# A change to a kernel

A Trainium2 kernel in raw Bass. Each change is traced through the code before it is run; then its result is given, and at the end why.

## The inputs

From the reference program:

~~~python
kernel_name = 'mk_gnn_preln_d4_gnn_r16_48b6d7'
~~~

The reference program's inputs, by name, type and shape:

~~~text
x: float32 [6250, 128]
src: int32 [106250]
dst: int32 [106250]
edge_weight: float32 [106250]
L0_gnn_reaction_features: float32 [3125, 128]
L0_gnn_W: float32 [2, 128, 128]
L0_gnn_att: float32 [2, 256]
L0_gnn_bias: float32 [2, 128]
L0_gnn_gamma: float32 [2, 128]
L0_gnn_beta: float32 [2, 128]
L1_gnn_mW1: float32 [256, 128]
L1_gnn_mb1: float32 [128]
L1_gnn_mW2: float32 [128, 128]
L1_gnn_mb2: float32 [128]
L1_gnn_uW1: float32 [256, 128]
L1_gnn_ub1: float32 [128]
L1_gnn_uW2: float32 [128, 128]
L1_gnn_ub2: float32 [128]
L2_gnn_W_src: float32 [128, 128]
L2_gnn_b_src: float32 [128]
L2_gnn_W_dst: float32 [128, 128]
L2_gnn_b_dst: float32 [128]
L2_gnn_W1a: float32 [128, 128]
L2_gnn_W1b: float32 [128, 128]
L2_gnn_b1: float32 [128]
L2_gnn_W2: float32 [128, 128]
L2_gnn_b2: float32 [128]
L2_gnn_W3: float32 [128, 128]
L2_gnn_b3: float32 [128]
L2_gnn_ln_g: float32 [128]
L2_gnn_ln_b: float32 [128]
L2_gnn_Wg1a: float32 [128, 128]
L2_gnn_Wg1b: float32 [128, 128]
L2_gnn_bg1: float32 [128]
L2_gnn_Wg2: float32 [128, 1]
L2_gnn_bg2: float32 [1]
L2_gnn_W_out: float32 [128, 128]
L2_gnn_b_out: float32 [128]
L3_gnn_W1: float32 [128, 128]
L3_gnn_a_src1: float32 [4, 32]
L3_gnn_a_dst1: float32 [4, 32]
L3_gnn_b1: float32 [128]
L3_gnn_W2: float32 [128, 128]
L3_gnn_a_src2: float32 [4, 32]
L3_gnn_a_dst2: float32 [4, 32]
L3_gnn_b2: float32 [128]
~~~

## The kernel

This version passes the check below. Parts that the changes do not touch are left out, as marked.

~~~python
from contextlib import ExitStack
import numpy as np
import concourse.bass as bass
from concourse import mybir
F32 = mybir.dt.float32
I32 = mybir.dt.int32
BF16 = mybir.dt.bfloat16
ALU = mybir.AluOpType
ACT = mybir.ActivationFunctionType
AX = mybir.AxisListType
N = 6250
K = 106250
D = 128
RF = 3125
NB = 49
P0, C0 = 125, 850
TC = 10
NG = 232
NT = 4 * NG
U = 8
BIG = 1e30
TINY = 1e-37
EPS = 1e-5
TW = 132
GROUPS = [(b, min(4, NB - b)) for b in range(0, NB, 4)]
def build(nc, a, out):
    ctx = ExitStack()
    dram = lambda n, s, d=F32: nc.dram_tensor(n, s, d, kind="Internal").ap()
    sb = lambda n, s, d=F32: ctx.enter_context(nc.sbuf_tensor(n, s, d))
    sem = lambda n: ctx.enter_context(nc.semaphore(n))
    with ctx:
        recd = [dram(f"recd{o}", (128 * NT, 4)) for o in range(2)]
        tab = {w: dram(f"tab{w}", (NB * 128, w)) for w in (TW, 128, 256)}
# ... lines 34 to 38 left out
        REC = sb("REC", [128, 2, NT, 4])
        IDX = sb("IDX", [128, 3, NT], I32)
        NV = sb("NV", [128, NB, 12])
        WT = sb("WT", [128, 1400])
        WK = sb("WK", [128, 8704])
        ident = sb("ident", [128, 128])
        iof = sb("iof", [128, 128])
        STG = sb("STG", [128, 8, 4], I32)
        PS = ctx.enter_context(nc.psum_tensor("PS", [128, 8, 512], F32))
        BLK = REC[:, :, :, :].rearrange("p o (t k) f -> p o t (k f)", k=2)[:, :, :, 3].bitcast(I32)
        ENG = {"pe": nc.tensor, "dve": nc.vector, "act": nc.scalar, "pool": nc.gpsimd, "sp": nc.sync}
        prog = {k: [] for k in ENG}
# ... lines 51 to 64 stand in the diff
                    eng.drain().then_inc(bar.sem, 1)
                    eng.wait_ge(bar.sem, goal)
                prog[e].append(f)
        def chains(gens):
            lists = [list(g) for g in gens]
            lanes = [[] for _ in range(min(len(lists), 4))]
            for i, l in enumerate(lists):
                lanes[i % len(lanes)] += l
            for n in range(max(len(l) for l in lanes)):
                for i, l in enumerate(lanes):
                    if n >= len(l):
                        continue
                    e, fn = l[n]
                    cc, cd = chain_c[i], chain_d[i]
                    wc, wd = cc.at, cd.at
                    if e == "sp":
                        k = fn(None)
                        cd.at += 16 * k
                    else:
                        cc.at += 1
                    def f(eng, e=e, fn=fn, cc=cc, cd=cd, wc=wc, wd=wd):
                        if wc:
                            eng.wait_ge(cc.sem, wc)
                        if wd:
                            eng.wait_ge(cd.sem, wd)
                        if e == "sp":
                            fn(lambda o, i_: eng.dma_start(o, i_, allow_slow_non_contiguous=True).then_inc(cd.sem, 16))
                        else:
                            fn(eng).then_inc(cc.sem, 1)
                    prog[e].append(f)
# ... lines 95 to 132 left out
        CH = C0 // TC
# ... lines 134 to 136 left out
        for ch in range(CH):
            if o + W1C > caps[j]:
                o, j = 0, j + 1
            ob_at.append(flats[j][0:P0, o:o + W1C].bitcast(BF16))
            o += W1C
        b2 = B2
        srci = b2[0:P0, 0:850].bitcast(I32)
        dsti = b2[0:P0, 850:1700].bitcast(I32)
        lowi = b2[0:P0, 1700:2550].bitcast(I32)
        blki = b2[0:P0, 2550:3400].bitcast(I32)
        blkf = b2[0:P0, 3400:4250]
        posf = b2[0:P0, 4250:5100]
# ... lines 149 to 155 stand in the diff
        mask = WK[0:P0, 3500:3990]
        cnt = WK[0:P0, 4000:4049]
        cnti = WK[0:P0, 4050:4099].bitcast(I32)
        cnt2 = WK[0:P0, 4100:4149]
        base = [WK[0:P0, 4150 + 50 * i:4199 + 50 * i] for i in range(2)]
        one49 = WK[0:P0, 4300:4349]
        zer = WK[0:P0, 4350:4360]
        IN_ = [WK[0:P0, 4400 + 500 * i:4890 + 500 * i] for i in range(2)]
        LT = WK[0:P0, 5400:5464].bitcast(BF16)
        ON = WK[0:P0, 5500:5564].bitcast(BF16)
        dfl = REC[:, 0, :, :]
        first = [
# ... lines 168 to 173 left out
            op("pool", "affine", out=LT[:, 0:P0], in_=LT[:, 0:P0], compare_op=ALU.is_gt, fill=-1.0,
               base=0, pattern=[[1, P0]], channel_multiplier=-1),
# ... lines 176 to 180 left out
            op("dve", "memset", dfl[:, :, 0], -1.0),
            dmas([(recd[o].rearrange("(p t) f -> p (t f)", p=128), dfl.rearrange("p t f -> p (t f)"))
                  for o in range(2)]),
            dmas([(srci, a["src"].rearrange("(p t) -> p t", p=P0)),
                  (dsti, a["dst"].rearrange("(p t) -> p t", p=P0)),
                  (ew, a["edge_weight"].rearrange("(p t) -> p t", p=P0))]),
        ]
        chains([first])
# ... lines 189 to 196 stand in the diff
                op("dve", "tensor_copy", blkf, blki),
                op("dve", "tensor_copy", rec[:, :, 0], lowi),
                op("dve", "tensor_copy", rec[:, :, 1].bitcast(I32), oth),
# ... lines 200 to 206 stand in the diff
                    eng.tensor_tensor(
                        ob_at[ch].rearrange("p (b t) -> p b t", t=TC),
                        blkf[:, ch * TC:ch * TC + TC].unsqueeze(1).broadcast_to([P0, NB, TC]),
                        iof[0:P0, 0:NB].unsqueeze(2).broadcast_to([P0, NB, TC]),
                        ALU.is_equal).then_inc(c_ob.sem, 1)
            prog["dve"].append(f)
            def f(eng, a_ob=a_ob):
                for ch in range(CH):
                    eng.wait_ge(c_ob.sem, a_ob + ch + 1)
                    mm = eng.matmul(PS[0:P0, 0, 0:490], ON[:, 0:P0], ob_at[ch], start=(ch == 0), stop=(ch == CH - 1))
                mm.then_inc(c_mm.sem, 1)
# ... lines 218 to 224 stand in the diff
                op("dve", "tensor_copy", cnti, cnt2),
                op("dve", "tensor_scalar", cnti, cnti, 8, None, ALU.arith_shift_right),
                op("dve", "tensor_copy", cnt2, cnti),
                op("dve", "tensor_scalar", cnt2, cnt2, 256.0, None, ALU.mult),
# ... lines 229 to 235 stand in the diff
                    if ch >= 2:
                        eng.wait_ge(c_v.sem, a_v + ch - 1)
                    q = 2 * (ch % 2)
                    eng.matmul(PS[0:P0, q, 0:490], LT[:, 0:P0], ob_at[ch], start=True, stop=True)
                    eng.matmul(PS[0:P0, q + 1, 0:490], ON[:, 0:P0], ob_at[ch], start=True,
                               stop=True).then_inc(c_mm.sem, 1)
            prog["pe"].append(f)
            def f(eng, a_mm=a_mm, a_x=a_x):
                x = a_x
                for ch in range(CH):
                    q = 2 * (ch % 2)
                    bt = lambda v: v.rearrange("p (b t) -> p b t", t=TC)
                    eng.wait_ge(c_mm.sem, a_mm + ch + 1)
                    I_ = IN_[ch % 2]
                    eng.tensor_tensor_scan(I_, mask, PS[0:P0, q + 1, 0:490], 0.0, ALU.mult,
                                           ALU.add).then_inc(c_x.sem, 1)
                    eng.wait_ge(c_x.sem, x + 1)
                    eng.tensor_tensor(base[(ch + 1) % 2], base[ch % 2], bt(I_)[:, :, TC - 1],
                                      ALU.add).then_inc(c_x.sem, 1)
                    eng.tensor_tensor(V_[0], PS[0:P0, q, 0:490], I_, ALU.add).then_inc(c_x.sem, 1)
                    eng.wait_ge(c_x.sem, x + 3)
                    eng.tensor_tensor(bt(V_[1]), bt(V_[0]), base[ch % 2].unsqueeze(2).broadcast_to([P0, NB, TC]),
                                      ALU.add).then_inc(c_x.sem, 1)
                    eng.wait_ge(c_x.sem, x + 4)
                    eng.tensor_tensor(V_[2], V_[1], ob_at[ch], ALU.mult).then_inc(c_x.sem, 1)
                    eng.wait_ge(c_x.sem, x + 5)
                    eng.tensor_reduce(posf[:, ch * TC:ch * TC + TC], V_[2].rearrange("p (b t) -> p t b", t=TC),
                                      AX.X, ALU.add).then_inc(c_v.sem, 1)
                    x += 5
            prog["dve"].append(f)
# ... lines 266 to 272 stand in the diff
                op("dve", "tensor_scalar", posi, posi, 127, None, ALU.bitwise_and),
                op("dve", "tensor_copy", posf, posi),
                op("dve", "tensor_copy", sti, t1i),
# ... lines 276 to 291 stand in the diff
                op("dve", "tensor_copy", IDX[:, o, :], REC[:, o, :, 1].bitcast(I32)),
            ]
# ... lines 294 to 301 stand in the diff
                L = max(s_[0] for x in list_ for s_ in x)
                j0 = -(-(L + 8) // U) * U
                j1 = NG // U * U
                def f(eng, list_=list_, L=L, j0=j0, j1=j1):
                    def step(j, u):
                        for together in list_:
                            left = [(s_[0], s_[1], s_[2] if len(s_) > 2 else 0) for s_ in together
                                    if not isinstance(j, int) or 0 <= j - s_[0] < NG]
                            parts, turn_ = [], 0
                            while left or parts:
                                for s_ in [x for x in left if x[2] <= turn_]:
                                    left.remove(s_)
                                    parts.append(s_[1](eng, j - s_[0], (u - s_[0]) % U))
                                parts = [p for p in parts if p is not None and next(p, p) is not p]
                                turn_ += 1
                    for j in range(j0):
                        step(j, j % U)
                    with eng.Fori(j0 // U, j1 // U) as i:
                        for u in range(U):
                            step(i * U + u, u)
                    for j in range(j1, NG + L):
                        step(j, j % U)
                prog[e].append(f)
        P = {n: Count("p_" + n) for n in ("ix", "oh", "pt", "ot", "sv", "e", "ex", "r", "ag", "u", "x", "m",
                                          "zt", "h1", "p2", "h2", "p3", "z3", "mv", "th", "rs", "gf", "e1", "n1", "xr", "xt",
                                          "tm", "m1", "m2", "m3", "m4", "m5", "m6", "m7",
                                          "ns", "s2", "dd", "e2", "e3", "xa", "xb", "xc", "xd")}
        PG_ = [Count(f"p_g{r}") for r in range(8)]
        def blocks(eng, o, g):
            _, v = nc.values_load_multi_w_load_instructions(
                BLK[0:1, o, bass.ds(g * 2, 2)], engines=[eng.engine], min_val=0, max_val=NB - 1,
# ... lines 333 to 341 left out
        def wait(eng, n, at, g, ahead=1, k=1):
            if isinstance(g, int) and g + ahead <= 0:
                return
            eng.wait_ge(P[n].sem, (g + ahead) * k + at[n])
        def gather(idx, table, G, at, atg, last, n=4):
            def numbers(eng, g, r):
                wait(eng, last, at, g, -n)
                if isinstance(g, int):
                    if g >= n:
                        eng.wait_ge(PG_[r % n].sem, atg[r % n] + 64 * (g // n))
                else:
                    eng.wait_ge(PG_[r % n].sem, (g - r % n) * (64 // n) + atg[r % n])
                wait(eng, "gf", at, g, 0)
                eng.tensor_copy(STG[:, r % n, :], IDX[:, idx, sl(None, g)]).then_inc(P["gf"].sem, 1)
            def rows(eng, g, r):
                if isinstance(g, int):
                    wait(eng, last, at, g, 1 - n)
                    wait(eng, "gf", at, g, 1)
                for k in range(4):
                    eng.indirect_dma_start(
                        out=G[:, r % n, k, :], out_offset=None, in_=table,
                        in_offset=bass.IndirectOffsetOnAxis(ap=STG[:, r % n, k:k + 1], axis=0)
                    ).then_inc(PG_[r % n].sem, 16)
            return [(0, numbers), (1, rows)]
        def gathered(eng, g, r, atg, n=4):
            if isinstance(g, int):
                eng.wait_ge(PG_[r % n].sem, atg[r % n] + 64 * (g // n + 1))
            else:
                eng.wait_ge(PG_[r % n].sem, (g - r % n) * (64 // n) + (64 + atg[r % n]))
        def sl(t, g, n=4):
            return slice(g * n, g * n + n) if isinstance(g, int) else bass.ds(g * n, n)
        def low(o, g):
            return REC[:, o, sl(None, g), 0].unsqueeze(2).broadcast_to([128, 4, 128])
        io4 = iof[:, :].unsqueeze(1).broadcast_to([128, 4, 128])
        def onehot(o, OH, cmp, at, free):
            def fn(eng, g, r):
                if free:
                    wait(eng, free, at, g, -7)
                eng.tensor_tensor(OH[:, r, :, :], io4, low(o, g), cmp).then_inc(P["oh"].sem, 1)
            return fn
        def pe_t(OH, at, bank):
            def fn(eng, g, r):
                wait(eng, "oh", at, g)
                wait(eng, "ot", at, g, -len(bank) + 1)
                for k in range(4):
                    t = eng.transpose(PS[:, bank[r % len(bank)], 128 * k:128 * k + 128], OH[:, r, k, :], ident[:, :])
# ... lines 388 to 395 left out
        def pe_sv(o, OT, SELF, W, SV, at, free, nbuf):
            def fn(eng, g, r):
# ... lines 398 to 400 left out
                for k in range(4):
                    mm = eng.matmul(SV(r, k), OT[:, r % 2, 128 * k:128 * k + 128],
                                    SELF[:, bass.ds(v[k // 2] * W, W)], start=True, stop=True)
                mm.then_inc(P["sv"].sem, 1)
            return fn
        def pe_ag(OH, R, W, AG, at, nbuf):
            def fn(eng, g, r):
                wait(eng, "r", at, g)
                wait(eng, "x", at, g, -nbuf + 1, 2)
                for k in range(4):
                    mm = eng.matmul(AG(r, k // 2), OH[:, r, k, :], R[:, r % 2, k, 0:W], start=k % 2 == 0,
                                    stop=k % 2 == 1)
                mm.then_inc(P["ag"].sem, 1)
            return fn
        def dve_u(o, W, AG, at):
            accf = ACC[:, :, :].rearrange("p b d -> p (b d)")
            def fn(eng, g, r):
                v = blocks(eng, o, g)
                wait(eng, "ag", at, g)
                for k in range(2):
                    d = accf[:, bass.ds(v[k] * 133, W)]
# ... lines 422 to 435 left out
        def softmax_pass(o, Hn, spare, weights):
            areas = [[WK[:, 0:7900], 0]] + [[v, 0] for v in spare]
            def room(*shape):
                n = int(np.prod(shape))
                area = next(x for x in areas if x[1] + n <= x[0].shape[1])
                v = area[0][:, area[1]:area[1] + n]
                area[1] += n
                names = "abcd"[:len(shape)]
                return v.rearrange("p (" + " ".join(names) + ") -> p " + " ".join(names),
                                   **{names[i]: shape[i] for i in range(1, len(shape))})
            Q = 4 * Hn
            HW = 33 if Hn == 4 else 129
            WR = Hn * HW + (1 if weights else 0)
            G = room(8, 4, TW)
            OH = room(8, 4, 128)
            VA = room(NT)
# ... lines 452 to 458 stand in the diff
            OLD = room(2, 3 * Hn)
            T2, L2 = (room(2, 2 * Hn) for _ in range(2))
            SM = room(4, 2 * Hn)
            DD = room(4, 6 * Hn)
            EX = room(8, 6 * Hn)
            EW, NBIG = room(2, 4), room(1)
            NSB = room(2, 2 * 2 * Hn).bitcast(BF16)
            SPB = room(NB * 2 * Hn).bitcast(BF16)
            at, atg = begin()
# ... lines 468 to 472 left out
            kh = lambda v: v.rearrange("p (k h) -> p k h", h=Hn)
            XC = 2 if Hn == 4 else 1
            TF = SELF.rearrange("p (b c) -> p b c", c=2 * Hn)[:, :, 0:Hn]
            TP = SPB.rearrange("p (b c h) -> p b c h", c=4, h=Hn)
            TR = XR[:, 0, :, :].rearrange("p q n -> p (q n)")[:, 0:NB * Hn].rearrange("p (b h) -> p b h", h=Hn)
            chains([[op("dve", "memset", NBIG, -BIG),
                     op("dve", "tensor_scalar", VA, REC[:, o, :, 0], 0.0, None, ALU.is_ge),
                     op("dve", "tensor_copy", TP[:, :, 0, :], TF),
                     op("dve", "tensor_tensor", TR, TF, TP[:, :, 0, :], ALU.subtract),
                     op("dve", "tensor_copy", TP[:, :, 1, :], TR),
# ... lines 483 to 507 stand in the diff
                    k, h = q // Hn, q % Hn
                    c = (k // 2 * Hn + h) * 2 + k % 2
                    if Hn == 1 and q == 0:
                        wait(eng, "tm", at, g, -1)
                        c0 = 4 * (r % 2)
                    if Hn == 4 and q % 8 == 0:
                        wait(eng, "tm", at, g * 2 + q // 8, -1)
                        c0 = 0
                    c += c0
                    t = eng.transpose(PS[:, c // 4, 128 * (c % 4):128 * (c % 4) + 128], XR[:, r % XN, q, :],
# ... lines 518 to 522 left out
            def d_m(eng, g, r):
# ... lines 524 to 535 left out
                for k in range(2):
                    m = SELF[:, bass.ds(v[k] * (2 * Hn) + Hn, Hn)]
# ... lines 538 to 540 left out
                    eng.tensor_copy(OLD[:, k, 0:Hn], SELF[:, bass.ds(v[k] * (2 * Hn), Hn)])
# ... lines 542 to 546 left out
                eng.tensor_tensor(OLD[:, :, 2 * Hn:3 * Hn], OLD[:, :, Hn:2 * Hn], kh(TM), ALU.max)\
# ... lines 548 to 550 left out
                eng.tensor_tensor(t2(T2), t2(OLD)[:, :, 1:3, :],
                                  OLD[:, :, 0:Hn].unsqueeze(2).broadcast_to([128, 2, 2, Hn]), ALU.add)\
# ... lines 553 to 559 left out
                eng.tensor_tensor(kh(DD[:, r % 4, Q:6 * Hn]), L2[:, :, 0:Hn], L2[:, :, Hn:2 * Hn], ALU.subtract)
                yield
                wait(eng, "m6", at, g)
                eng.tensor_tensor(kh(RES), L2[:, :, Hn:2 * Hn], nb[:, :, 0, :], ALU.subtract)\
# ... lines 564 to 566 left out
                eng.tensor_copy(nb[:, :, 1, :], kh(RES)).then_inc(P["mv"].sem, 1)
                yield
                wait(eng, "mv", at, g)
                eng.tensor_tensor(nb[:, :, 2, :], kh(RES), nb[:, :, 1, :], ALU.subtract).then_inc(P["ns"].sem, 1)
            def p_s2(eng, g, r):
# ... lines 572 to 574 left out
                for k in range(4):
                    eng.matmul(S2_[:, 6 * Hn * k:6 * Hn * k + 3 * Hn], OT[:, r % 4, 128 * k:128 * k + 128],
                               SPB[:, bass.ds(v[k // 2] * (4 * Hn), 3 * Hn)], start=True, stop=True)
# ... lines 578 to 582 left out
            def d_dd(eng, g, r):
# ... lines 584 to 590 left out
                eng.tensor_tensor(kh(E), G[:, r, :, 128:128 + Hn], SM[:, :, 0:Hn], ALU.add)\
# ... lines 592 to 595 left out
                yield
                wait(eng, "e2", at, g)
                eng.tensor_tensor(kh(E), kh(LR), SM[:, :, Hn:2 * Hn], ALU.subtract).then_inc(P["e3"].sem, 1)
                yield
                wait(eng, "e3", at, g)
                eng.tensor_tensor(kh(DD[:, r % 4, 0:Q]), kh(E),
                                  VA[:, sl(None, g)].unsqueeze(2).broadcast_to([128, 4, Hn]), ALU.mult)\
                   .then_inc(P["p2"].sem, 1)
# ... lines 604 to 609 stand in the diff
                ex = kh(EX[:, r, 0:Q])
                if Hn == 4:
                    R4 = R[:, q, :, 0:132].rearrange("p k (h c) -> p k h c", c=33)
                    eng.tensor_copy(R4[:, :, :, 32], ex)
                    yield
                    eng.tensor_tensor(R4[:, :, :, 0:32], G[:, r, :, 0:128].rearrange("p k (h c) -> p k h c", c=32),
                                      ex.unsqueeze(3).broadcast_to([128, 4, 4, 32]), ALU.mult)\
                       .then_inc(P["r"].sem, 1)
                    return
                w = REC[:, o, sl(None, g), 2]
                eng.tensor_tensor(EW[:, q, :], EX[:, r, 0:Q], w, ALU.mult).then_inc(P["p3"].sem, 1)
                eng.tensor_copy(R[:, q, :, 128], EX[:, r, 0:Q])
                eng.scalar_tensor_tensor(R[:, q, :, 129], w, -1.0, w, ALU.mult, ALU.max)
                yield
                wait(eng, "p3", at, g)
                eng.tensor_tensor(R[:, q, :, 0:128], G[:, r, :, 0:128],
                                  EW[:, q, :].unsqueeze(2).broadcast_to([128, 4, 128]), ALU.mult)\
                   .then_inc(P["r"].sem, 1)
            def p_ag(eng, g, r):
                wait(eng, "r", at, g)
                wait(eng, "xb", at, g, -1)
                for k in range(4):
                    mm = eng.matmul(AG(r, k // 2), OH[:, r, k, :], R[:, r % 2, k, 0:WR], start=k % 2 == 0,
                                    stop=k % 2 == 1)
                mm.then_inc(P["ag"].sem, 1)
            def d_u(eng, g, r):
                v = blocks(eng, o, g)
                wait(eng, "ag", at, g)
                for k in range(2):
                    wait(eng, "xa" if k else "xb", at, g, k)
                    d = accf[:, bass.ds(v[k] * 133, Hn * HW)]
                    f = EX[:, r, Q + k * Hn:Q + k * Hn + Hn]
                    if Hn == 4:
                        d4 = d.rearrange("p (h c) -> p h c", c=33)
                        eng.tensor_tensor(d4, d4, f.unsqueeze(2).broadcast_to([128, 4, 33]), ALU.mult)\
# ... lines 645 to 649 left out
                        continue
                    i = eng.scalar_tensor_tensor(d, d, f, AG(r, k)[:, 0:129], ALU.mult, ALU.add)
                    if weights == 2:
                        b = nvf[:, bass.ds(v[k] * 12 + 6, 1)]
                        i = eng.tensor_tensor(b, b, AG(r, k)[:, 129:130], ALU.add)
                    i.then_inc(P["xb" if k else "xa"].sem, 1)
                    yield
            def a_ot(eng, g, r):
                wait(eng, "pt", at, g)
# ... lines 659 to 666 stand in the diff
            end({"gf": 1, "oh": 1, "pt": 1, "ot": 1, "e1": 1, "e2": 1, "e3": 1, "n1": 1, "xr": 1, "xt": XC,
                 "tm": XC, "mv": 1, "m1": 1, "m2": 1, "m3": 1, "m4": 1, "m5": 1, "m6": 1, "m7": 1, "ns": 1, "s2": 1,
                 "dd": 1, "p2": 1, "ex": 1, "p3": 1 if weights else 0, "r": 1, "ag": 1, "xa": 1, "xb": 1,
                 "xc": 1 if Hn == 4 else 0, "xd": 1 if Hn == 4 else 0}, 8)
            barrier()
        def attention_pass(o, idx, kind):
            wk[0] = 0
            Hn = 4 if kind == "gat" else 1
            KS = {"a1": 2, "a2": 1, "gat": 8}[kind]
            WR = {"a1": 130, "a2": 129, "gat": 132}[kind]
            G = work(4, 4, TW)
            OH = work(8, 4, 128)
            OT = work(2, 512)
            R = work(2, 4, 133)
# ... lines 681 to 684 left out
            EX = work(4, 4, Hn)
            at, atg = begin()
# ... lines 687 to 690 left out
            def d_e(eng, g, r):
                gathered(eng, g, r, atg)
                wait(eng, "sv", at, g)
                wait(eng, "ex", at, g, -1)
# ... lines 695 to 697 left out
                es = G[:, r % 4, :, 128:128 + Hn]
                t, s = G[:, r % 4, :, 128:129], G[:, r % 4, :, 129:130]
                a0 = es if kind != "a2" else t
                eng.tensor_tensor(E[:, q, :, :], a0, svv(r, 0, Hn), ALU.add).then_inc(n0.sem, 1)
                eng.tensor_scalar(VA[:, q, :], REC[:, o, sl(None, g), 0], 0.0, None, ALU.is_ge).then_inc(n0.sem, 1)
# ... lines 703 to 709 left out
                eng.tensor_tensor(DD[:, q, :, :], E[:, q, :, :], VA[:, q, :].unsqueeze(2).broadcast_to([128, 4, Hn]),
                                  ALU.mult).then_inc(P["p2"].sem, 1)
            def a_ex(eng, g, r):
                wait(eng, "p2", at, g)
                wait(eng, "r", at, g, -3)
                eng.activation(EX[:, r % 4, :, :], DD[:, r % 2, :, :], ACT.Exp).then_inc(P["ex"].sem, 1)
            def d_r(eng, g, r):
                wait(eng, "ex", at, g)
                wait(eng, "ag", at, g, -1)
                q = r % 2
                if kind == "gat":
                    eng.tensor_copy(R[:, q, :, 128:132], EX[:, r % 4, :, :])
                    eng.tensor_tensor(
                        R[:, q, :, 0:128].rearrange("p k (h c) -> p k h c", c=32),
                        G[:, r % 4, :, 0:128].rearrange("p k (h c) -> p k h c", c=32),
                        EX[:, r % 4, :, :].unsqueeze(3).broadcast_to([128, 4, 4, 32]), ALU.mult).then_inc(P["r"].sem, 1)
                    return
                w2 = REC[:, o, sl(None, g), 2]
                if kind == "a1":
                    eng.tensor_copy(R[:, q, :, 128:129], EX[:, r % 4, :, :])
                eng.scalar_tensor_tensor(R[:, q, :, WR - 1], w2, -1.0, w2, ALU.mult, ALU.max)
                eng.tensor_tensor(LR[:, q, :, 0], EX[:, r % 4, :, 0], w2, ALU.mult).then_inc(P["p3"].sem, 1)
                wait(eng, "p3", at, g)
                eng.tensor_tensor(R[:, q, :, 0:128], G[:, r % 4, :, 0:128],
                                  LR[:, q, :, 0:1].broadcast_to([128, 4, 128]), ALU.mult).then_inc(P["r"].sem, 1)
            run_pipeline({
                "pool": gather(idx, tab[TW], G, at, atg, "r"),
                "dve": [(6, dve_u(o, WR, AG, at)), (4, d_r), (3, d_e), (0, onehot(o, OH, ALU.is_equal, at, "ag"))],
                "act": [(3, a_ex), (1, act_ot(OT, at, [0, 1]))],
                "pe": [(5, pe_ag(OH, R, WR, AG, at, 2)), (2, pe_sv(o, OT, SELF, KS, SV, at, "p2", 2)),
                       (1, pe_t(OH, at, [0, 1]))],
            })
            end({"gf": 1, "oh": 1, "pt": 1, "ot": 1, "sv": 1, "e": 4, "p2": 1, "ex": 1, "r": 1, "ag": 1, "x": 2,
                 "p3": 0 if kind == "gat" else 1})
            barrier()
        def l1_pass():
            wk[0] = 0
            G = work(4, 4, 128)
            OH = work(8, 4, 128)
            OT = work(2, 512)
            R = work(2, 4, 133)
            Z = B2[:, 6400:7424].rearrange("p (a b) -> p a b", b=512)
            at, atg = begin()
# ... lines 753 to 755 left out
            def d_z(eng, g, r):
                gathered(eng, g, r, atg)
                wait(eng, "sv", at, g)
                wait(eng, "r", at, g, -1)
                eng.tensor_tensor(Z[:, r % 2, :], PS[:, 2 + r % 2, :], G[:, r % 4, :, :].rearrange("p k d -> p (k d)"),
                                  ALU.add).then_inc(P["e"].sem, 1)
            def a_r(eng, g, r):
                wait(eng, "e", at, g)
                wait(eng, "ag", at, g, -1)
                eng.activation(R[:, r % 2, :, 0:128], Z[:, r % 2, :].rearrange("p (k d) -> p k d", d=128),
                               ACT.Relu).then_inc(P["r"].sem, 1)
            chains([[op("dve", "memset", R[:, :, :, 128], 1.0)]])
            barrier()
            run_pipeline({
                "pool": gather(0, tab[128], G, at, atg, "e"),
                "dve": [(5, dve_u(0, 129, AG, at)), (3, d_z), (0, onehot(0, OH, ALU.is_equal, at, "ag"))],
                "act": [(3, a_r), (1, act_ot(OT, at, [0, 1]))],
                "pe": [(4, pe_ag(OH, R, 129, AG, at, 2)), (2, pe_sv(0, OT, SELF, 128, SV, at, "e", 2)),
                       (1, pe_t(OH, at, [0, 1]))],
            })
            end({"gf": 1, "oh": 1, "pt": 1, "ot": 1, "sv": 1, "e": 1, "r": 1, "ag": 1, "x": 2})
            barrier()
        def l2_pass(W2, W3, Wg2, b2c, b3b, bg2h):
            wk[0] = 0
            OH = work(8, 4, 128)
            OT = work(2, 512)
            R = work(2, 4, 133)
# ... lines 783 to 789 left out
            G = hf[:, 0:4096].rearrange("p (r k d) -> p r k d", r=4, k=4)
# ... lines 791 to 793 left out
            at, atg = begin()
# ... lines 795 to 800 left out
            def d_z(eng, g, r):
                gathered(eng, g, r, atg)
                wait(eng, "sv", at, g)
                wait(eng, "zt", at, g, -1)
                eng.tensor_tensor(Z[:, r % 2, :], svf, G[:, r % 4, :, :].rearrange("p k d -> p (k d)"),
# ... lines 806 to 822 left out
            def a_h2(eng, g, r):
                wait(eng, "p2", at, g)
                wait(eng, "p3", at, g, 0)
                eng.activation(H2, PS[:, 5, :], ACT.Gelu, bias=b2c).then_inc(P["h2"].sem, 1)
# ... lines 827 to 834 left out
            def a_th(eng, g, r):
                wait(eng, "p3", at, g)
                wait(eng, "r", at, g, -1)
                eng.activation(TH[:, r % 2, :], GL, ACT.Tanh, bias=bg2h, scale=0.5).then_inc(P["th"].sem, 1)
            def d_z3(eng, g, r):
# ... lines 840 to 843 left out
                eng.tensor_tensor(Z3[:, q, :].rearrange("p (k d) -> p k d", d=128),
                                  PS[:, 5, :].rearrange("p (k d) -> p k d", d=128),
                                  b3b.unsqueeze(1).broadcast_to([128, 4, 128]), ALU.add).then_inc(P["z3"].sem, 1)
# ... lines 847 to 862 left out
            def d_r(eng, g, r):
                q = r % 2
                wait(eng, "rs", at, g)
                wait(eng, "ag", at, g, -1)
                eng.tensor_copy(R[:, q, :, 128], GT[:, q, :])
                eng.tensor_tensor(GW[:, q, :], GT[:, q, :], RS[:, q, :], ALU.mult).then_inc(P["ix"].sem, 1)
                wait(eng, "ix", at, g)
                for k in range(4):
                    i = eng.tensor_scalar(R[:, q, k, 0:128], Z3[:, q, 128 * k:128 * k + 128], MV[:, q, k, 0:1],
                                          GW[:, q, k:k + 1], ALU.subtract, ALU.mult)
                i.then_inc(P["r"].sem, 1)
            chains([[op("dve", "memset", PW, -0.5)]])
            barrier()
            run_pipeline({
                "pool": [(6, q_rs)] + gather(0, tab[256], G, at, atg, "e"),
                "dve": [(9, dve_u(0, 129, AG, at)), (3, d_z), (6, d_z3), (7, d_r),
                        (0, onehot(0, OH, ALU.is_equal, at, "ag"))],
                "act": [(6, a_th), (5, a_h2), (4, a_h1), (1, act_ot(OT, at, [0]))],
                "pe": [(6, p_3), (1, pe_t(OH, at, [0])), (8, pe_ag(OH, R, 129, AG, at, 1)), (5, p_2), (4, p_zt),
                       (2, pe_sv(0, OT, SELF, 256, SV, at, "e", 1))],
            })
            end({"gf": 1, "oh": 1, "pt": 1, "ot": 1, "sv": 1, "e": 1, "zt": 1, "h1": 1, "p2": 1, "h2": 1, "p3": 1,
                 "th": 1, "z3": 1, "m": 2, "mv": 1, "rs": 1, "ix": 1, "r": 1, "ag": 1, "x": 2})
            barrier()
        def bcast(v, n):
            return row(v).broadcast_to([128, n])
# ... lines 889 to 902 left out
        def norm_relu():
            return stats(X) + [
                op("dve", "stt", NMN, MVN[:, :, 0], -1.0, RSN, ALU.mult, ALU.mult),
                many("act", [("act", (H[:, b, :], X[:, b, :], ACT.Relu),
                              {"bias": NMN[:, b:b + 1], "scale": RSN[:, b:b + 1]}) for b in range(NB)]),
# ... lines 908 to 922 left out
                                  {"start": j == 0, "stop": j == len(terms) - 1}))
            return many("pe", calls)
        def prod(lane, n, W):
            return PS[:, 2 * lane:2 * lane + 2, :].rearrange("p b (q c) -> p (b q) c", c=256)[:, 0:n, 0:W]
        def lanes(make):
            chains([make(i % 4, b0, n) for i, (b0, n) in enumerate(GROUPS)])
            barrier()
        def rep(v, n):
# ... lines 931 to 941 stand in the diff
            att = WT[:, 130:132]
            bia, gam, bet = (WT[:, 140 + 128 * i:268 + 128 * i] for i in range(3))
            WTt = lane_buf(0, 0)[:, 0:128]
            RFt = ACC[:, 0:25, 0:128]
            steps = [
                dmas([(Wc[:, 0:128], a["L0_gnn_W"][l]),
                      (att, a["L0_gnn_att"][l].rearrange("(c p) -> p c", p=128)),
                      (bia, bcast(a["L0_gnn_bias"][l], 128)),
# ... lines 950 to 961 left out
            chains([steps])
            barrier()
            def l0_nodes(i, b0, n):
                HT = lane_buf(i, 0)
                TS = WK[:, 2048 + 4 * TW * i:2048 + 4 * TW * (i + 1)].rearrange("p (b c) -> p b c", c=TW)
                out_ = turn(i, lambda b: H[:, b, :], b0, n, HT) + [
# ... lines 968 to 971 left out
                    dmas([(rows_of(tab[TW], b0, n, TW), TS[:, 0:n, :])]),
# ... lines 973 to 982 left out
            chains([[
                op("dve", "tensor_copy", SF[:, :, 0], NV[:, :, 4]),
                op("dve", "memset", SF[:, :, 1], -BIG),
                op("dve", "memset", flat(ACC[:, :, :]), 0.0),
            ]])
            barrier()
            softmax_pass(0, 1, [B2[:, 200:NB * 260]], 1 if l else 2)
            chains([[
# ... lines 991 to 1000 left out
                op("dve", "tensor_tensor", ACC[:, 0:25, 0:128], ACC[:, 0:25, 0:128],
                   S2[:, 0:25].unsqueeze(2).broadcast_to([128, 25, 128]), ALU.mult),
                op("dve", "tensor_copy", ACC[:, :, 128:130], NV[:, :, 4:6]),
                op("dve", "tensor_copy", B2[:, 0:NB], NV[:, :, 0]),
                dmas([(rows_of(tab[TW], 0, 25, TW), ACC[:, 0:25, 0:TW])]),
                op("dve", "memset", flat(ACC[:, :, :]), 0.0),
            ]])
            barrier()
            attention_pass(1, 2, "a2")
            A = ACC[:, :, 0:128]
            per = lambda v: v.unsqueeze(2).broadcast_to([128, NB, 128])
            chains([[
# ... lines 1013 to 1027 left out
            barrier()
# ... lines 1029 to 1032 left out
        chains([[
# ... lines 1034 to 1038 left out
        barrier()
        SQ = B2[:, 0:NB * 128].rearrange("p (b c) -> p b c", c=128)
        def l1_nodes(i, b0, n):
            HT, TS = lane_buf(i, 0), lane_buf(i, 1).rearrange("p (b c) -> p b c", c=128)
            return turn(i, lambda b: H[:, b, :], b0, n, HT) + [
# ... lines 1044 to 1046 left out
                dmas([(rows_of(tab[128], b0, n, 128), TS[:, 0:n, :])]),
# ... lines 1048 to 1050 left out
        def l1_after(i, b0, n):
            HT, HU, TS = lane_buf(i, 0), lane_buf(i, 1), lane_buf(i, 2).rearrange("p (b c) -> p b c", c=128)
            tb = lambda b: TS[:, b - b0, :]
            return turn(i, lambda b: ACC[:, b, 0:128], b0, n, HT) + [
                product(i, n, [(HT, w2)], 128),
                op("dve", "tensor_tensor", TS[:, 0:n, :], ACC[:, b0:b0 + n, 128:129].broadcast_to([128, n, 128]),
# ... lines 1057 to 1069 left out
        chains([norm_relu()])
        barrier()
# ... lines 1072 to 1082 left out
        steps = [
            dmas([(W2, g("W2")), (W3, g("W3")), (Wo, g("W_out")), (b3b, bcast(g("b3"), 128)),
                  (gb, bcast(g("ln_g"), 128)), (bb, bcast(g("ln_b"), 128)), (bob, bcast(g("b_out"), 128)),
                  (Wg2, g("Wg2")), (b2c, col(g("b2"))), (bg2, bcast(g("bg2"), 1)),
# ... lines 1087 to 1093 left out
        for i in range(2):
            second = WK[:, 256 + 256 * i:512 + 256 * i]
            steps += [
# ... lines 1097 to 1100 left out
                op("dve", "tensor_copy", tmp[2 + i], bsd[:, i:i + 1].broadcast_to([128, 128])),
# ... lines 1102 to 1104 left out
        steps.append(op("dve", "tensor_tensor", bsr[1], bsr[1], b1g, ALU.add))
        chains([steps])
        barrier()
        SB = B2[:, 0:NB * 256].rearrange("p (b c) -> p b c", c=256)
        def l2_nodes(i, b0, n):
            HT = WK[:, 2048 + 512 * i:2560 + 512 * i]
            TS = WK[:, 4096 + 960 * 0 + 1024 * i:5120 + 1024 * i].rearrange("p (b c) -> p b c", c=256)
            return turn(i, lambda b: H[:, b, :], b0, n, HT) + [
                product(i, n, [(HT, Wsd[0])], 256),
                op("dve", "tensor_tensor", TS[:, 0:n, :], prod(i, n, 256), rep(bsr[0], n), ALU.add),
                dmas([(rows_of(tab[256], b0, n, 256), TS[:, 0:n, :])]),
# ... lines 1116 to 1119 left out
        chains([[dmas([(xs, flat(X[:, :, :]))])]])
        barrier()
        l2_pass(W2, W3, Wg2, b2c, b3b, bg2)
        chains([[dmas([(flat(X[:, :, :]), xs)])]])
        barrier()
        def l2_after(i, b0, n):
            HT, TS, TU = (lane_buf(i, j) for j in range(3))
            TS, TU = (v.rearrange("p (b c) -> p b c", c=128) for v in (TS, TU))
            return [
                op("dve", "tensor_tensor", TS[:, 0:n, :], ACC[:, b0:b0 + n, 0:128], rep(gb, n), ALU.mult),
                op("dve", "tensor_tensor", TU[:, 0:n, :], ACC[:, b0:b0 + n, 128:129].broadcast_to([128, n, 128]),
# ... lines 1131 to 1138 left out
        chains([norm_relu()])
        barrier()
        HN = B2[:, 400:400 + NB * TW].rearrange("p (b c) -> p b c", c=TW)
        SF = B2[:, 0:NB * 8].rearrange("p (b c) -> p b c", c=8)
        for d in range(2):
# ... lines 1144 to 1149 left out
            steps = [
# ... lines 1151 to 1160 left out
            chains([steps])
            barrier()
# ... lines 1163 to 1170 left out
            chains([[
                dmas([(rows_of(tab[TW], 0, NB, TW), HN)] + ([(xs, flat(H[:, :, :]))] if d == 0 else [])),
            ]])
            barrier()
            Q1 = WK[:, 8000:8196].rearrange("p (b c) -> p b c", c=4)
            AH = ACC[:, :, 0:132].rearrange("p b (h c) -> p b h c", c=33)
            chains([[
# ... lines 1178 to 1180 left out
            barrier()
            softmax_pass(d, 4, [flat(H[:, :, :]), B2[:, 6900:NB * 260]], 0)
            chains([[
                op("dve", "recip", Q1, AH[:, :, :, 32]),
                op("dve", "tensor_scalar", Q1, Q1, 0.5, None, ALU.mult),
            ] + [op("dve", "tensor_tensor", AH[:, :, h, 0:32], AH[:, :, h, 0:32],
                    Q1[:, :, h:h + 1].broadcast_to([128, NB, 32]), ALU.mult) for h in range(4)] + [
# ... lines 1188 to 1191 left out
            barrier()
        chains([[dmas([(out[0:(NB - 1) * 128, :].rearrange("(b p) d -> p b d", p=128), X[:, 0:NB - 1, :]),
                       (out[(NB - 1) * 128:N, :], X[0:N - (NB - 1) * 128, NB - 1, :])])]])
        end_c, end_v = chain_d[0], chain_d[0].at
# ... lines 1196 to 1216 left out
~~~

## The check

Each version is built for the chip and then run in the instruction-level simulator with its race detector on. The run must end, and the outputs must be finite and agree with the reference within bounds. A version can fail by a data race, a semaphore race, a deadlock, NaN or inf, wrong values, a read of memory that it has not written, or a refusal by the build. The simulator fills memory that was never written with NaN and refuses most reads of bytes that still belong to an earlier tile. The race detector takes semaphore waits and drains, with what follows from them, as order. Queue order serves between TensorE's matmuls and transposes, except in the row-tile case below; on another engine it does not order a compute instruction's write after an earlier compute instruction's read, whatever the distance. It also counts as data races, when nothing orders them, two engines on one PSUM bank and 32-partition quadrant, reads included; two matmuls from different row tiles of one tiling mode into one bank and quadrant; and two Pool instructions in which different Q7 cores both read or both write the same 16 partitions, the cores being counted from each operand's start partition. A wait on an engine's compute instruction covers its earlier compute instructions. Most reads of SBUF or PSUM bytes last written under another tensor's name are refused, padding included.

## Change 1, to the kernel above

~~~diff
--- before.py
+++ after.py
@@ -51,14 +51,17 @@
         class Count:
             def __init__(self, name):
                 self.sem, self.at = sem(name), 0
-        bar = Count("bar")
+        bars = [Count("bar"), Count("bar4")]
         chain_c = [Count(f"ch{i}") for i in range(4)]
         chain_d = [Count(f"cd{i}") for i in range(4)]
-        def barrier():
-            bar.at += 5
+        def barrier(without=()):
+            bar = bars[len(without)]
+            bar.at += 5 - len(without)
             goal = bar.at
             for e in ENG:
-                def f(eng, goal=goal, e=e, landed=[(c.sem, c.at) for c in chain_d if c.at]):
+                if e in without:
+                    continue
+                def f(eng, bar=bar, goal=goal, e=e, landed=[(c.sem, c.at) for c in chain_d if c.at]):
                     if e == "sp":
                         for s_, v_ in landed:
                             eng.wait_ge(s_, v_)
@@ -149,7 +152,8 @@
         posi = b2[0:P0, 5100:5950].bitcast(I32)
         t1i = b2[0:P0, 5950:6800].bitcast(I32)
         sti = b2[0:P0, 6800:7650]
-        rec = b2[0:P0, 7650:7650 + 3400].rearrange("p (t f) -> p t f", f=4)
+        rec_ = [b2[0:P0, 7650:7650 + 3400].rearrange("p (t f) -> p t f", f=4), REC[0:P0, 1, 0:C0, :]]
+        posi_ = [posi, b2[0:P0, 11050:11900].bitcast(I32)]
         ew = WK[0:P0, 0:850]
         T_ = WK[0:P0, 1000:1490]
         V_ = [WK[0:P0, 1500 + 500 * i:1990 + 500 * i] for i in range(4)]
@@ -189,8 +193,9 @@
         barrier()
         c_ob, c_mm, c_v, c_w, c_x, c_y = (Count(n) for n in ("c_ob", "c_mm", "c_v", "c_w", "c_x", "c_y"))
         s_sc = Count("s_sc")
-        for o in range(2):
+        def rank(o, without):
             key, oth = (dsti, srci) if o == 0 else (srci, dsti)
+            rec, posi = rec_[o], posi_[o]
             chains([[
                 op("dve", "tensor_scalar", lowi, key, 127, None, ALU.bitwise_and),
                 op("dve", "tensor_scalar", blki, key, 7, None, ALU.arith_shift_right),
@@ -200,7 +205,7 @@
                 op("dve", "tensor_copy", rec[:, :, 2], ew),
                 op("dve", "tensor_copy", rec[:, :, 3].bitcast(I32), blki),
             ]])
-            barrier()
+            barrier(without)
             a_ob, a_mm, a_v = c_ob.at, c_mm.at, c_v.at
             def f(eng):
                 for ch in range(CH):
@@ -218,7 +223,7 @@
             prog["pe"].append(f)
             c_ob.at += CH
             c_mm.at += 1
-            barrier()
+            barrier(without)
             chains([[
                 op("dve", "reduce", cnt, PS[0:P0, 0, 0:490].rearrange("p (b t) -> p b t", t=TC), AX.X, ALU.add),
                 op("dve", "tensor_scalar", cnt2, cnt, 255.0, None, ALU.add),
@@ -229,7 +234,7 @@
                 op("dve", "scan", cnt, one49, cnt2, 0.0, ALU.mult, ALU.add),
                 op("dve", "tensor_tensor", base[0], cnt, cnt2, ALU.subtract),
             ]])
-            barrier()
+            barrier(without)
             a_mm, a_v, a_x = c_mm.at, c_v.at, c_x.at
             def f(eng, a_v=a_v):
                 for ch in range(CH):
@@ -266,7 +271,7 @@
             c_mm.at += CH
             c_v.at += CH
             c_x.at += 5 * CH
-            barrier()
+            barrier(without)
             chains([[
                 op("dve", "tensor_copy", posi, posf),
                 op("dve", "tensor_scalar", t1i, posi, 7, None, ALU.arith_shift_right),
@@ -276,16 +281,16 @@
                 op("dve", "stt", posf, posf, float(NT), sti, ALU.mult, ALU.add),
                 op("dve", "tensor_copy", posi, posf),
             ]])
-            barrier()
-            def f(eng, o=o, goal=s_sc.at + 16 * C0):
+        def scatter(o):
+            def f(eng, goal=s_sc.at + 16 * C0):
                 for t in range(C0):
                     eng.indirect_dma_start(
-                        out=recd[o], out_offset=bass.IndirectOffsetOnAxis(ap=posi[:, t:t + 1], axis=0),
-                        in_=rec[:, t, :], in_offset=None).then_inc(s_sc.sem, 16)
+                        out=recd[o], out_offset=bass.IndirectOffsetOnAxis(ap=posi_[o][:, t:t + 1], axis=0),
+                        in_=rec_[o][:, t, :], in_offset=None).then_inc(s_sc.sem, 16)
                 eng.wait_ge(s_sc.sem, goal)
             prog["pool"].append(f)
             s_sc.at += 16 * C0
-            barrier()
+        def ordered(o):
             steps = [
                 dmas([(REC[:, o, :, :].rearrange("p t f -> p (t f)"),
                        recd[o].rearrange("(p t) f -> p (t f)", p=128))]),
@@ -294,8 +299,13 @@
             if o == 1:
                 steps.append(op("dve", "tensor_scalar", IDX[:, 2, :], REC[:, 1, :, 1].bitcast(I32),
                                 RF - 1, None, ALU.min))
-            chains([steps])
-            barrier()
+            return steps
+        rank(0, ())
+        barrier()
+        scatter(0)
+        rank(1, ("pool",))
+        barrier()
+        scatter(1)
         def run_pipeline(stages):
             for e, list_ in stages.items():
                 list_ = [x if isinstance(x, list) else [x] for x in list_]
@@ -452,7 +462,7 @@
             XN = 2 if Hn == 4 else 4
             XR = room(XN, Q, 128)
             OT = room(4, 256).bitcast(BF16)
-            N1 = room(1 if Hn == 1 else 2, 512)
+            N1 = room(512)
             R = room(2, 4, 133)
             TM, E, LR, RES = (room(Q) for _ in range(4))
             TM, RES = TM[:, 0:2 * Hn], RES[:, 0:2 * Hn]
@@ -483,25 +493,18 @@
                      op("dve", "tensor_tensor", TP[:, :, 2, :], TR, TP[:, :, 1, :], ALU.subtract)]])
             barrier()
             def a_x(eng, g, r):
-                if Hn == 1:
-                    wait(eng, "oh", at, g)
-                    wait(eng, "xr", at, g, 0)
-                if Hn == 1:
-                    eng.activation(N1[:, 0, :], OH[:, r, :, :].rearrange("p k n -> p (k n)"), ACT.Identity, bias=NBIG,
-                                   scale=BIG).then_inc(P["n1"].sem, 1)
+                wait(eng, "oh", at, g)
+                wait(eng, "xr", at, g, 0)
+                eng.activation(N1, OH[:, r, :, :].rearrange("p k n -> p (k n)"), ACT.Identity, bias=NBIG,
+                               scale=BIG).then_inc(P["n1"].sem, 1)
                 gathered(eng, g, r, atg, 8)
                 wait(eng, "xt", at, g * XC, -XN * XC + XC)
                 wait(eng, "n1", at, g)
                 for q in range(Q):
                     k = q // Hn
-                    i = eng.activation(XR[:, r % XN, q, :], N1[:, r % 2 if Hn == 4 else 0, 128 * k:128 * k + 128], ACT.Identity,
+                    i = eng.activation(XR[:, r % XN, q, :], N1[:, 128 * k:128 * k + 128], ACT.Identity,
                                        bias=G[:, r, k, 128 + q % Hn:129 + q % Hn])
                 i.then_inc(P["xr"].sem, 1)
-            def q_n1(eng, g, r):
-                wait(eng, "oh", at, g)
-                wait(eng, "xr", at, g, -1)
-                eng.tensor_scalar(N1[:, r % 2, :], OH[:, r, :, :].rearrange("p k n -> p (k n)"), BIG, -BIG,
-                                  ALU.mult, ALU.add).then_inc(P["n1"].sem, 1)
             def p_xt(eng, g, r):
                 wait(eng, "xr", at, g)
                 for q in range(Q):
@@ -604,6 +607,13 @@
             def a_ex(eng, g, r):
                 wait(eng, "p2", at, g)
                 eng.activation(EX[:, r, :], DD[:, r % 4, :], ACT.Exp).then_inc(P["ex"].sem, 1)
+            def q_r(eng, g, r):
+                wait(eng, "ag", at, g, -1)
+                wait(eng, "ex", at, g)
+                R4 = R[:, r % 2, :, 0:132].rearrange("p k (h c) -> p k h c", c=33)
+                eng.tensor_tensor(R4[:, :, :, 0:32], G[:, r, :, 0:128].rearrange("p k (h c) -> p k h c", c=32),
+                                  kh(EX[:, r, 0:Q]).unsqueeze(3).broadcast_to([128, 4, 4, 32]), ALU.mult)
+                eng.tensor_copy(R4[:, :, :, 32], kh(EX[:, r, 0:Q])).then_inc(P["r"].sem, 1)
             def d_r(eng, g, r):
                 q = r % 2
                 wait(eng, "ex", at, g)
@@ -659,8 +669,8 @@
                 wait(eng, "s2", at, g, -3)
                 eng.activation(OT[:, r % 4, :], PS[:, 4, :], ACT.Copy).then_inc(P["ot"].sem, 1)
             run_pipeline({
-                "pool": gather(o, tab[TW], G, at, atg, "r", 8) + ([(1, q_n1)] if Hn == 4 else []),
-                "dve": [[(5, d_dd), (3, d_m), (8, d_u), (6, d_r, 2), (0, onehot(o, OH, ALU.is_equal, at, None), 4)]],
+                "pool": gather(o, tab[TW], G, at, atg, "r", 8) ,
+                "dve": [[(5, d_dd), (3, d_m), (8, d_u), (0, onehot(o, OH, ALU.is_equal, at, None), 1), (6, d_r, 1 if Hn == 1 else 0)]],
                 "act": [(1, a_x), (1, a_ot), (5, a_ex)],
                 "pe": [(1, pe_t(OH, at, [4])), (7, p_ag), (2, p_xt), (4, p_s2)],
             })
@@ -931,11 +941,13 @@
             return v.unsqueeze(1).broadcast_to([128, n, v.shape[1]])
         def rows_of(table, b0, n, w):
             return table[b0 * 128:(b0 + n) * 128, 0:w].rearrange("(b p) c -> p b c", p=128)
-        chains([[
+        chains([ordered(0) + [
             op("dve", "memset", X[:, NB - 1, :], 0.0),
             dmas([(X[:, b:b + 4, :], rows_of(a["x"], b, 4, 128)) for b in range(0, NB - 1, 4)] + [
                   (X[0:N - (NB - 1) * 128, NB - 1, :], a["x"][(NB - 1) * 128:N, :])]),
         ] + norm_relu()])
+        barrier()
+        chains([ordered(1)])
         barrier()
         for l in range(2):
             Wc = WT[:, 0:130]
~~~

### Trace

1. The hunks, in order.
 - `bars` adds semaphore "bar4". `barrier(without)` skips engines, with goal step `5 - len(without)`.
 - `rec_`: slot 1 is `REC[0:P0, 1, 0:C0, :]`. `posi_`: slot 1 is b2 11050:11900.
 - The loop over `o` becomes `rank(o, without)`, with four inner barriers.
 - `scatter(o)` holds the 850 indirect DMAs. `ordered(o)` returns the loads of REC and IDX.
 - New sequence: rank 0, barrier, scatter 0, rank 1 without pool, barrier, scatter 1.
 - `N1 = room(512)` for both head counts. ACT writes N1 in both, and `q_n1` goes.
 - `q_r` is added. The DVE list reorders onehot (turn 4 to 1) and `d_r` (turn 2 to 1 or 0).
 - `ordered(0)` joins the X chain, then barrier, `ordered(1)`, barrier.

2. Barrier counts. With `without=("pool",)`, `bars[1].at` goes 4, 8, 12, 16 over rank 1. Four engines each run `eng.drain().then_inc(bar.sem, 1)` and wait for the goal. `bar=bar` is bound as a default, so a late call cannot pick the other Count. Could an early increment meet a later goal? An engine reaches its second increment only after seeing 4, which needs all four. Pool may add to "bar" early after scatter 0, but that goal also needs the four others. Closed.

3. Rank 1 beside scatter 0. Pool reads `posi_[0]` (b2 5100:5950) and `rec_[0]` (7650:11050). Rank 1 writes lowi and blki (1700:3400), blkf and posf (3400:5100), t1i and sti (5950:7650), `posi_[1]` (11050:11900) and REC plane 1. None meets the Pool reads. `rec, posi = rec_[o], posi_[o]` is local, so the `posi` copies go to the new slot. The printed rank ops are on DVE and PE, so none waits behind Pool's scatter. B2 is used elsewhere up to NB*260 = 12740, so 11900 is inside.

4. Do the one-hot chunks `ob_at` lie in REC plane 1 or in the B2 tail? The definitions of `flats` and `caps` are left out. The chunks are 85 of 490 bf16, 245 words each. No printed line places them in either area.

5. REC plane 1 as scatter source. The default fill memsets `dfl`, plane 0, and both `recd` DMAs read it, so plane 1 is free. Rank 1 writes fields 0 to 3 of 850 records before the full barrier and scatter 1, so each row [125, 4] has been written.

6. Scatter 1 has no barrier behind it. The next emitted chain is `ordered(0) + [...] + norm_relu()`. Its DMA reads `recd[0]`; Pool waited for s_sc >= 13600 and joined a full barrier before that. It writes REC plane 0 and IDX, while scatter 1 reads plane 1 and b2 11050:11900 and writes `recd[1]`. X and H are not read by the scatter. Does `stats` use the B2 tail as scratch? Its lines, and the places of MVN, RSN and NMN, are left out; the printed lines show no clash. A Pool op in `stats` would merely queue behind the scatter.

7. `ordered(1)` comes after a full barrier, which Pool enters only past `wait_ge(s_sc.sem, goal)` = 27200. The overwrite of plane 1 is then ordered after the source reads, and `recd[1]` is complete. IDX plane 2 is made in the same list.

8. N1 on ACT for Hn = 4. NBIG is memset for both cases. ACT computes OH*1e30 - 1e30 in one fused operation: 0 at a hit, -1e30 elsewhere, as the Pool form did. Before writing, `wait(eng, "xr", at, g, 0)` asks for all of groups 0 to g-1, so the single buffer's readers have finished. At g = 0 the wait returns. `wait(eng, "n1", at, g)` orders the read of N1. Count "n1" still rises by one per group.

9. Does removing `q_n1` drop an order that Pool needed? `rows(j-1)` overwrites the G slot of group j-9. `numbers(j)`, issued just before, waits r >= j-8, so groups up to j-9 are done. DVE waited ex(j-9) before that r, and ACT's `a_x(j-9)` came before that ex. G stays protected.

10. Onehot at turn 1, `free` None. Step j writes OH slot j%8, last read by group j-8. At turn 0 the generator `d_u` of group j-8 runs its first part, with `wait(eng, "ag", at, g)`. `p_ag(j-8)` follows `pe_t` and `p_xt` of that group on PE, and `p_xt` waited for xr, which covers ACT's OH read. At turn 1 the wait has been issued. For j = 0 to 7 there is no earlier user; at j = 8 `d_u(0)` is active; in the loop, j from 16, it always is; at j = 231 `d_u(223)` is.

11. `d_r` at turn 0 for Hn = 4. It writes R slot (j-6)%2, last read by `p_ag(j-8)`. All four generators are only created at first, then advanced in list order: d_dd, d_m, d_u, d_r. So `d_u`'s ag wait precedes the R copy. At j = 6, 7 the slots are new; at j = 8 `d_u(0)` guards; at j = 237 `d_u(229)` does. For Hn = 1, `d_r` starts at turn 1, and the same wait, through r(j-8), also protects EW. The inc of r sits on the last R write.

12. Can the earlier wait on ex(j-6) close a cycle? `a_ex(j-6)` runs at ACT step j-1 after `a_x(j-2)` and `a_ot(j-2)`. These need oh(j-2), xt(j-4), pt(j-2), s2 to group j-6 and the gather of j-2. PE supplies them at steps j-2 and j-1, the latter's first item. PE's own waits go back to r(j-9), tm(j-5), ns(j-6): DVE steps at most j-2. p2(j-6) comes from DVE step j-1. Pool's `numbers(j-1)` needs r to group j-10. Nothing depends on DVE step j.

13. Space for Hn = 4. WK: G 4224, VA to 5152, OT to 6176, N1 to 6688, R to 7752, small buffers to 7881. OH 4096 goes in H and XR 4096 in the B2 spare of 5840. SM, DD, EX, NSB and SPB fit behind OH in H. R now fits WK below 7900. All operands start at partition 0. `q_r` is never listed, so it emits nothing.

14. Weighing. No step gives a fault. The riskiest new accesses are DVE's R copy and onehot at earlier turns, closed by `d_u`'s `wait(eng, "ag", at, g)`. The unseen part is scratch of `stats` and `flats` against the widened live ranges; a clash there with what a scatter in flight still reads would be a data race. The forecast is a pass.

Verdict before the run: it passes the check (chance of passing: 77 in 100).

### Result

The version passed the check.

## Why change 1 passed

A near version failed with a semaphore race:

~~~text
SemaphoreRace: Pool (I-3225) increments semaphore 100:bar from 50 to 51 and is not ordered after SP (I-81)'s wait for it >= 34, which can be met by Activation (I-10234) (incremented it to 31), PE (I-14737) (incremented it to 32), DVE (I-28725) (incremented it to 34) and also by Activation (I-10234) (incremented it to 31), PE (I-14737) (incremented it to 32), DVE (I-28725) (incremented it to 34), PE (I-14909) (incremented it to 38) and this update: on hardware the wait may pass after either.
~~~

From that version to this one (the hunks that bear on the fault; 5 others are left out):

~~~diff
--- before.py
+++ after.py
@@ -52,8 +52,9 @@
             def __init__(self, name):
                 self.sem, self.at = sem(name), 0
-        bar = Count("bar")
+        bars = [Count("bar"), Count("bar4")]
         chain_c = [Count(f"ch{i}") for i in range(4)]
         chain_d = [Count(f"cd{i}") for i in range(4)]
         def barrier(without=()):
+            bar = bars[len(without)]
             bar.at += 5 - len(without)
             goal = bar.at
@@ -61,5 +62,5 @@
                 if e in without:
                     continue
-                def f(eng, goal=goal, e=e, landed=[(c.sem, c.at) for c in chain_d if c.at]):
+                def f(eng, bar=bar, goal=goal, e=e, landed=[(c.sem, c.at) for c in chain_d if c.at]):
                     if e == "sp":
                         for s_, v_ in landed:
~~~

The place that breaks most easily is the partial barrier in `rank(1, ("pool",))`, which runs while Pool is still in `scatter(0)`. `bar = bars[len(without)]` gives the four-engine barriers their own semaphore, and `bar=bar` binds it in each closure. On "bar4" all four participants must add before a goal is met, and Pool never adds to it. On "bar" every goal counts all five engines, so no engine's next addition can stand in for a missing one.

The near version kept one `bar = Count("bar")` for both kinds, with `bar.at += 5 - len(without)`. Pool skips the partial barriers, so after its scatter its next addition goes to the same semaphore that SP, PE, DVE and ACT are using for partial goals. The message shows this: SP's wait for `>= 34` can be met by the partial barrier's own additions, or with PE's later one (to 38) and Pool's unordered one counted in. A goal could then be reached with one participant missing. The deciding rule is the detector's: an increment that a wait did not count and that could stand in for a counted one must be ordered after that wait or after the increments that the wait counted. The diff between the versions has 5 other hunks that are not shown, but the message names only "bar".

The trace in hindsight. Step 2 decided it: "bar4" is met only by its four members, and Pool's early addition to "bar" cannot complete a five-engine goal. It did not name the shared counter as the hazard that the second Count removes.

Step 4's doubt about `ob_at`, and step 6's about `stats`, rested on left-out lines; the pass settles both for the simulator, not for a chip. Step 13's sum also leans on partly printed areas.

To carry over. When some engines skip a barrier, check that each addition of a skipping engine to the semaphore is ordered after the others' waits on a partial goal or after the additions that those waits count; a separate semaphore per set of participants closed it here.
